# Strassen query projection: which head pairs finish their block sums in SBUF rather than PSUM, and the bank and scratch hand-over that follows

A Trainium2 kernel in raw Bass, reviewed for correctness before it was run.

## The reference

~~~python
import numpy as np
import jax
import jax.numpy as jnp
def _softmax(x, axis=-1):
    return jax.nn.softmax(x, axis=axis)
def _gelu(x):
    return jax.nn.gelu(x, approximate=True)
def _silu(x):
    return jax.nn.silu(x)
def _sigmoid(x):
    return jax.nn.sigmoid(x)
def _layernorm(x, axis=-1, eps=1e-05):
    m = jnp.mean(x, axis=axis, keepdims=True)
    v = jnp.var(x, axis=axis, keepdims=True)
    return (x - m) / jnp.sqrt(v + eps)
def _scatter_add(tgt, idx, src, axis=0):
    return tgt.at[idx].add(src)
def _segment_sum(src, seg, n):
    return jax.ops.segment_sum(src, seg, n)
kernel_name = 'mk_flamingo_gated_d2_seqx_r4_c8453c'
def setup_inputs(seed: int=0):
    np.random.seed(seed)
    _w = jnp.asarray
    def _rec_inputs():
        import jax
        import jax.numpy as jnp
        _rk = jax.random.key(seed)
        x = -0.000125 + 0.9999 * jax.random.normal(jax.random.fold_in(_rk, 1), (8, 256, 1024), jnp.float32)
        _lenS = 256 - jax.random.randint(jax.random.fold_in(_rk, 7), (8,), 0, max(1, 256 // 4) + 1, jnp.int32)
        _lenS2 = 256 - jax.random.randint(jax.random.fold_in(_rk, 8), (8,), 0, max(1, 256 // 4) + 1, jnp.int32)
        _ctx_4096P = jax.random.normal(jax.random.fold_in(_rk, 11), (8, 16, 1024), jnp.float32)
        _ctx_4096c = jax.random.dirichlet(jax.random.fold_in(_rk, 511), 0.3 * jnp.ones((16,), jnp.float32), (8, 256))
        _ctx_4096t = jnp.einsum('bsk,bkd->bsd', _ctx_4096c, _ctx_4096P)
        _ctx_4096t = _ctx_4096t * jax.lax.rsqrt(jnp.mean(jnp.square(_ctx_4096t)) + 1e-12) * 0.953939
        ctx_4096 = -1.52775e-05 + 0.999936 * (_ctx_4096t + 0.3 * jax.random.normal(jax.random.fold_in(_rk, 611), (8, 256, 1024), jnp.float32))
        _validS = jnp.arange(256)[None, :] < _lenS[:, None]
        _validS2 = jnp.arange(256)[None, :] < _lenS2[:, None]
        _causal = jnp.tril(jnp.ones((256, 256), dtype=bool))
        mask_BxSxS2_ff1 = jnp.where(jnp.ones((8, 256, 256), dtype=bool), 1.0, 0.0).astype(jnp.float32)
        _g = jax.random.normal(jax.random.fold_in(_rk, 9001), (2, 2), jnp.float32)
        _g = jnp.sign(_g) * jnp.maximum(jnp.abs(_g), 1.0) + (_g == 0) * 1.0
        g_xattn = _g[0]
        g_ffn = _g[1]
        return (x, ctx_4096, mask_BxSxS2_ff1, g_xattn, g_ffn)
    x, ctx_4096, mask_BxSxS2_ff1, g_xattn, g_ffn = _rec_inputs()
    def _L0_xattn_setup():
        import jax, jax.numpy as jnp
        import numpy as np
        H = 8
        C = 2
        def _autocorrelation(Q, K, V):
            B, L, D = Q.shape
            d = D // H
            q = Q.reshape(B, L, H, d).transpose(0, 2, 1, 3)
            k = K.reshape(B, L, H, d).transpose(0, 2, 1, 3)
            v = V.reshape(B, L, H, d).transpose(0, 2, 1, 3)
            qf = jnp.fft.fft(q, axis=2)
            kf = jnp.fft.fft(k, axis=2)
            corr = jnp.fft.ifft(qf * jnp.conj(kf), axis=2).real
            topk = int(C * np.log(L))
            w, idx = jax.lax.top_k(corr.transpose(0, 1, 3, 2), topk)
            w = jax.nn.softmax(w, axis=-1)
            pos = jnp.arange(L)[:, None]
            out = jnp.zeros_like(v)
            for i in range(topk):
                g = jnp.minimum(idx[:, :, None, :, i] + pos, L - 1)
                out = out + w[:, :, None, :, i] * jnp.take_along_axis(v, g, axis=2)
            return out.transpose(0, 2, 1, 3).reshape(B, L, D)
        key = jax.random.key(seed)
        k1, k2, k3 = jax.random.split(key, 3)
        B, L, D = (16, 128, 1024)
        Q = jax.random.normal(k1, (B, L, D), dtype=jnp.float32)
        K = jax.random.normal(k2, (B, L, D), dtype=jnp.float32)
        V = jax.random.normal(k3, (B, L, D), dtype=jnp.float32)
        return {'Q': Q, 'K': K, 'V': V}
    _L0_xattn_all = _L0_xattn_setup()
    _L0_xattn_in = {k: v for k, v in _L0_xattn_all.items() if k in ()}
    del _L0_xattn_all
    def _L0_ffn_setup():
        import jax, jax.numpy as jnp
        import numpy as np
        RANKS = (8, 16, 32, 64)
        TOPK = 1
        SCALING = 1.0 / 4
        key = jax.random.key(seed)
        ks = jax.random.split(key, 7)
        D_IN, D_OUT, MAX_R, N_RANKS = (1024, 1024, 64, len(RANKS))
        B_, S_ = (4, 512)
        return {'hidden_states': jax.random.normal(ks[0], (B_, S_, D_IN), jnp.float32), 'W': jax.random.normal(ks[1], (D_OUT, D_IN), jnp.float32) * 0.02, 'b': jax.random.normal(ks[2], (D_OUT,), jnp.float32) * 0.02, 'A': jax.random.normal(ks[3], (MAX_R, D_IN), jnp.float32) * 0.02, 'B': jnp.zeros((D_OUT, MAX_R), jnp.float32) + jax.random.normal(ks[4], (D_OUT, MAX_R), jnp.float32) * 0.02, 'gate_w': jax.random.normal(ks[5], (N_RANKS, D_IN), jnp.float32) * 0.02, 'gate_b': jax.random.normal(ks[6], (N_RANKS,), jnp.float32) * 0.02}
    _L0_ffn_all = _L0_ffn_setup()
    _L0_ffn_in = {k: v for k, v in _L0_ffn_all.items() if k in ('W', 'b', 'A', 'B', 'gate_w', 'gate_b')}
    del _L0_ffn_all
    def _L1_xattn_setup():
        import jax, jax.numpy as jnp
        import numpy as np
        N_Q_HEADS = 32
        N_KV_HEADS = 8
        D_MODEL = 1024
        D_K = 128
        D_V = 128
        ROPE_BASE = 10000.0
        def _rope(x):
            d = x.shape[-1]
            s = x.shape[2]
            inv_freq = 1.0 / ROPE_BASE ** (jnp.arange(0, d, 2, dtype=jnp.float32) / d)
            ang = jnp.arange(s, dtype=jnp.float32)[:, None] * inv_freq[None, :]
            cos = jnp.concatenate([jnp.cos(ang), jnp.cos(ang)], axis=-1)[None, None]
            sin = jnp.concatenate([jnp.sin(ang), jnp.sin(ang)], axis=-1)[None, None]
            x1, x2 = (x[..., :d // 2], x[..., d // 2:])
            rot = jnp.concatenate([-x2, x1], axis=-1)
            return x * cos + rot * sin
        key = jax.random.key(seed)
        ks = jax.random.split(key, 8)
        bs, s = (2, 256)
        inp = {'query': jax.random.normal(ks[0], (bs, s, D_MODEL), dtype=jnp.float32), 'key': jax.random.normal(ks[1], (bs, s, D_MODEL), dtype=jnp.float32), 'value': jax.random.normal(ks[2], (bs, s, D_MODEL), dtype=jnp.float32), 'mask': jnp.ones((bs, s, s), dtype=jnp.float32), 'wq': jax.random.normal(ks[3], (D_MODEL, N_Q_HEADS * D_K), dtype=jnp.float32) * 0.02, 'wk': jax.random.normal(ks[4], (D_MODEL, N_KV_HEADS * D_K), dtype=jnp.float32) * 0.02, 'wv': jax.random.normal(ks[5], (D_MODEL, N_KV_HEADS * D_V), dtype=jnp.float32) * 0.02, 'wo': jax.random.normal(ks[6], (N_Q_HEADS * D_V, D_MODEL), dtype=jnp.float32) * 0.02}
        return inp
    _L1_xattn_all = _L1_xattn_setup()
    _L1_xattn_in = {k: v for k, v in _L1_xattn_all.items() if k in ('wq', 'wk', 'wv', 'wo')}
    del _L1_xattn_all
    def _L1_ffn_setup():
        import math
        import jax, jax.numpy as jnp
        import numpy as np
        SCALING = 16.0 / 32.0
        def real_fourier_orthogonal_multiply(c):
            n = c.shape[-1]
            sqrt_n = math.sqrt(n)
            pair_scale = math.sqrt(n / 2.0)
            max_f = (n - 1) // 2
            work = c.astype(jnp.float32)
            dc = (work[..., 0] * sqrt_n)[..., None].astype(jnp.complex64)
            cos = work[..., 1:1 + 2 * max_f:2] * pair_scale
            sin = work[..., 2:2 + 2 * max_f:2] * pair_scale
            mid = (cos - 1j * sin).astype(jnp.complex64)
            parts = [dc, mid]
            if n % 2 == 0:
                parts.append((work[..., -1] * sqrt_n)[..., None].astype(jnp.complex64))
            spectrum = jnp.concatenate(parts, axis=-1)
            return jnp.fft.irfft(spectrum, n=n, axis=-1).astype(c.dtype)
        key = jax.random.key(seed)
        ks = jax.random.split(key, 9)
        B, S, D_in, D_out, R0, R1, E = (4, 512, 1024, 1024, 32, 8, 3)
        x = jax.random.normal(ks[0], (B, S, D_in), dtype=jnp.float32)
        W_base = jax.random.normal(ks[1], (D_out, D_in), dtype=jnp.float32) * 0.02
        b_base = jax.random.normal(ks[2], (D_out,), dtype=jnp.float32) * 0.02
        enc0 = jax.random.normal(ks[3], (R0, D_in), dtype=jnp.float32) * 0.02
        enc1 = jax.random.normal(ks[4], (R1, D_in), dtype=jnp.float32) * 0.02
        coefs0 = jax.random.normal(ks[5], (E, D_out, R0), dtype=jnp.float32) * 0.02
        coefs1 = jax.random.normal(ks[6], (E, D_out, R1), dtype=jnp.float32) * 0.02
        mask0 = jax.random.randint(ks[7], (E, D_out, R0), 0, 2).astype(bool)
        mask1 = jax.random.randint(ks[8], (E, D_out, R1), 0, 2).astype(bool)
        return dict(x=x, W_base=W_base, b_base=b_base, enc0=enc0, enc1=enc1, coefs0=coefs0, coefs1=coefs1, mask0=mask0, mask1=mask1)
    _L1_ffn_all = _L1_ffn_setup()
    _L1_ffn_in = {k: v for k, v in _L1_ffn_all.items() if k in ('W_base', 'b_base', 'enc0', 'enc1', 'coefs0', 'coefs1', 'mask0', 'mask1')}
    del _L1_ffn_all
    return {'x': x, 'ctx_4096': ctx_4096, 'mask_BxSxS2_ff1': mask_BxSxS2_ff1, 'g_xattn': g_xattn, 'g_ffn': g_ffn, 'L0_ffn_W': _L0_ffn_in['W'], 'L0_ffn_b': _L0_ffn_in['b'], 'L0_ffn_A': _L0_ffn_in['A'], 'L0_ffn_B': _L0_ffn_in['B'], 'L0_ffn_gate_w': _L0_ffn_in['gate_w'], 'L0_ffn_gate_b': _L0_ffn_in['gate_b'], 'L1_xattn_wq': _L1_xattn_in['wq'], 'L1_xattn_wk': _L1_xattn_in['wk'], 'L1_xattn_wv': _L1_xattn_in['wv'], 'L1_xattn_wo': _L1_xattn_in['wo'], 'L1_ffn_W_base': _L1_ffn_in['W_base'], 'L1_ffn_b_base': _L1_ffn_in['b_base'], 'L1_ffn_enc0': _L1_ffn_in['enc0'], 'L1_ffn_enc1': _L1_ffn_in['enc1'], 'L1_ffn_coefs0': _L1_ffn_in['coefs0'], 'L1_ffn_coefs1': _L1_ffn_in['coefs1'], 'L1_ffn_mask0': _L1_ffn_in['mask0'], 'L1_ffn_mask1': _L1_ffn_in['mask1']}
def reference(x, ctx_4096, mask_BxSxS2_ff1, g_xattn, g_ffn, L0_ffn_W, L0_ffn_b, L0_ffn_A, L0_ffn_B, L0_ffn_gate_w, L0_ffn_gate_b, L1_xattn_wq, L1_xattn_wk, L1_xattn_wv, L1_xattn_wo, L1_ffn_W_base, L1_ffn_b_base, L1_ffn_enc0, L1_ffn_enc1, L1_ffn_coefs0, L1_ffn_coefs1, L1_ffn_mask0, L1_ffn_mask1):
    import jax
    import jax.numpy as jnp
    def _L0_xattn_ref(Q, K, V):
        import jax, jax.numpy as jnp
        import numpy as np
        H = 8
        C = 2
        def _autocorrelation(Q, K, V):
            B, L, D = Q.shape
            d = D // H
            q = Q.reshape(B, L, H, d).transpose(0, 2, 1, 3)
            k = K.reshape(B, L, H, d).transpose(0, 2, 1, 3)
            v = V.reshape(B, L, H, d).transpose(0, 2, 1, 3)
            qf = jnp.fft.fft(q, axis=2)
            kf = jnp.fft.fft(k, axis=2)
            corr = jnp.fft.ifft(qf * jnp.conj(kf), axis=2).real
            topk = int(C * np.log(L))
            w, idx = jax.lax.top_k(corr.transpose(0, 1, 3, 2), topk)
            w = jax.nn.softmax(w, axis=-1)
            pos = jnp.arange(L)[:, None]
            out = jnp.zeros_like(v)
            for i in range(topk):
                g = jnp.minimum(idx[:, :, None, :, i] + pos, L - 1)
                out = out + w[:, :, None, :, i] * jnp.take_along_axis(v, g, axis=2)
            return out.transpose(0, 2, 1, 3).reshape(B, L, D)
        return _autocorrelation(Q, K, V)
    def _L0_ffn_ref(hidden_states, W, b, A, B, gate_w, gate_b):
        import jax, jax.numpy as jnp
        import numpy as np
        RANKS = (8, 16, 32, 64)
        TOPK = 1
        SCALING = 1.0 / 4
        bsz, seq, d_in = hidden_states.shape
        out = jnp.einsum('bsd,od->bso', hidden_states, W) + b
        x = hidden_states.reshape(-1, d_in)
        scores = x @ gate_w.T + gate_b
        probs = jax.nn.softmax(scores, axis=-1)
        routing_weights, selected = jax.lax.top_k(probs, TOPK)
        routing_weights = routing_weights / jnp.sum(routing_weights, axis=-1, keepdims=True)
        lora_outputs = jnp.stack([x @ A[:r, :].T @ B[:, :r].T for r in RANKS], axis=1)
        sel = jnp.take_along_axis(lora_outputs, selected[:, :, None], axis=1)
        final = jnp.sum(sel * routing_weights[:, :, None], axis=1)
        return out + final.reshape(bsz, seq, -1)
    def _L1_xattn_ref(query, key, value, mask, wq, wk, wv, wo):
        import jax, jax.numpy as jnp
        import numpy as np
        N_Q_HEADS = 32
        N_KV_HEADS = 8
        D_MODEL = 1024
        D_K = 128
        D_V = 128
        ROPE_BASE = 10000.0
        def _rope(x):
            d = x.shape[-1]
            s = x.shape[2]
            inv_freq = 1.0 / ROPE_BASE ** (jnp.arange(0, d, 2, dtype=jnp.float32) / d)
            ang = jnp.arange(s, dtype=jnp.float32)[:, None] * inv_freq[None, :]
            cos = jnp.concatenate([jnp.cos(ang), jnp.cos(ang)], axis=-1)[None, None]
            sin = jnp.concatenate([jnp.sin(ang), jnp.sin(ang)], axis=-1)[None, None]
            x1, x2 = (x[..., :d // 2], x[..., d // 2:])
            rot = jnp.concatenate([-x2, x1], axis=-1)
            return x * cos + rot * sin
        bs, s, _ = query.shape
        g = N_Q_HEADS // N_KV_HEADS
        q = (query @ wq).reshape(bs, s, N_Q_HEADS, D_K).transpose(0, 2, 1, 3)
        k = (key @ wk).reshape(bs, s, N_KV_HEADS, D_K).transpose(0, 2, 1, 3)
        v = (value @ wv).reshape(bs, s, N_KV_HEADS, D_V).transpose(0, 2, 1, 3)
        q = _rope(q)
        k = _rope(k)
        scale = jnp.sqrt(jnp.float32(D_K))
        qg = q.reshape(bs, N_KV_HEADS, g, s, D_K)
        scores = jnp.einsum('bhgqd,bhkd->bhgqk', qg, k) / scale
        masked = jnp.where(mask[:, None, None].astype(bool), scores, -1000000000.0)
        w = jax.nn.softmax(masked, axis=-1)
        out = jnp.einsum('bhgqk,bhkd->bhgqd', w, v)
        out = out.reshape(bs, N_Q_HEADS, s, D_V).transpose(0, 2, 1, 3).reshape(bs, s, N_Q_HEADS * D_V)
        return out @ wo
    def _L1_ffn_ref(x, W_base, b_base, enc0, enc1, coefs0, coefs1, mask0, mask1):
        import math
        import jax, jax.numpy as jnp
        import numpy as np
        SCALING = 16.0 / 32.0
        def real_fourier_orthogonal_multiply(c):
            n = c.shape[-1]
            sqrt_n = math.sqrt(n)
            pair_scale = math.sqrt(n / 2.0)
            max_f = (n - 1) // 2
            work = c.astype(jnp.float32)
            dc = (work[..., 0] * sqrt_n)[..., None].astype(jnp.complex64)
            cos = work[..., 1:1 + 2 * max_f:2] * pair_scale
            sin = work[..., 2:2 + 2 * max_f:2] * pair_scale
            mid = (cos - 1j * sin).astype(jnp.complex64)
            parts = [dc, mid]
            if n % 2 == 0:
                parts.append((work[..., -1] * sqrt_n)[..., None].astype(jnp.complex64))
            spectrum = jnp.concatenate(parts, axis=-1)
            return jnp.fft.irfft(spectrum, n=n, axis=-1).astype(c.dtype)
        base = jnp.einsum('bsd,od->bso', x, W_base) + b_base
        e0 = jnp.einsum('bsd,rd->bsr', x, enc0)
        e1 = jnp.einsum('bsd,rd->bsr', x, enc1)
        w0 = coefs0 * mask0.astype(coefs0.dtype)
        w1 = coefs1 * mask1.astype(coefs1.dtype)
        decoded = jnp.einsum('bsr,eor->ebso', e0, w0) + jnp.einsum('bsr,eor->ebso', e1, w1)
        transformed = real_fourier_orthogonal_multiply(decoded)
        update = transformed.sum(axis=0)
        return base + update * SCALING
    x = x + jnp.tanh(g_xattn[0]) * _L0_xattn_ref(_layernorm(x, axis=-1), ctx_4096, ctx_4096)
    x = x + jnp.tanh(g_ffn[0]) * _L0_ffn_ref(_layernorm(x, axis=-1), L0_ffn_W, L0_ffn_b, L0_ffn_A, L0_ffn_B, L0_ffn_gate_w, L0_ffn_gate_b)
    x = x + jnp.tanh(g_xattn[1]) * _L1_xattn_ref(_layernorm(x, axis=-1), ctx_4096, ctx_4096, mask_BxSxS2_ff1, L1_xattn_wq, L1_xattn_wk, L1_xattn_wv, L1_xattn_wo)
    x = x + jnp.tanh(g_ffn[1]) * _L1_ffn_ref(_layernorm(x, axis=-1), L1_ffn_W_base, L1_ffn_b_base, L1_ffn_enc0, L1_ffn_enc1, L1_ffn_coefs0, L1_ffn_coefs1, L1_ffn_mask0, L1_ffn_mask1)
    return x
_drawn_inputs = setup_inputs
def setup_inputs(seed=0):
    import zlib
    import numpy as np
    out = dict(_drawn_inputs(seed))
    spreads = {'g_ffn': (-1.0, 0.6)}
    factors = {'L0_ffn_b': 5.956,
     'L0_ffn_gate_w': 2.756,
     'L0_ffn_gate_b': 8.0,
     'L1_ffn_b_base': 5.795,
     'L1_ffn_enc1': 5.264,
     'L1_ffn_coefs1': 5.517}
    for name, (base, spread) in spreads.items():
        noise = np.random.default_rng([zlib.crc32(name.encode()), seed]).standard_normal(out[name].shape)
        drawn = base * np.exp(spread * noise) if base else spread * noise
        out[name] = jnp.asarray(drawn.astype(out[name].dtype))
    for name, factor in factors.items():
        out[name] = (out[name] * factor).astype(out[name].dtype)
    return out
~~~

## The kernel before

This version passed the check below.

Parts that the change does not touch are left out, as marked.

~~~python
from contextlib import ExitStack
import numpy as np
import concourse.bass as bass
from concourse import mybir
F = mybir.dt.float32
R = mybir.dt.float32r
U8 = mybir.dt.uint8
U32 = mybir.dt.uint32
ALU = mybir.AluOpType
ACT = mybir.ActivationFunctionType
AX = mybir.AxisListType.X
P = 128
NB = 8
L = 256
D = 1024
T = NB * L
NT = T // P
C = D // P
H = 32
G = 8
TOPK = int(2 * np.log(L))
EPS = 1e-5
NEG = -1.0e30
SCALE = 1.0 / float(np.sqrt(np.float32(P)))
BIG = 1.0e9 / SCALE
FC, FS, FCK, FOC, FOS, FOCK, FOSK = [256 * i for i in range(7)]
IC, IS, OEC, OES, OOC, OOS = [1792 + 256 * i for i in range(6)]
NTAB = 1792 + 1536
# ... lines 29 to 65 left out
def rope_tables():
# ... lines 67 to 69 left out
    return np.stack([np.tile(np.concatenate([c, c]), (1, 2)), np.tile(np.concatenate([s, -s]), (1, 2))]).astype(np.float32)
class Signals:
# ... lines 72 to 75 left out
    def sem(self, name):
        if name not in self.sems:
            self.sems[name] = self.stack.enter_context(self.nc.semaphore(name))
# ... lines 79 to 113 left out
def flamingo(nc, x, ctx, ctxT, mask, gates, w0T, b0, agT, bT, gb, wq, wk, wv, wo,
             w1T, b1, enc, coef, cmask, tab, four, rope, ident, out):
    es = ExitStack()
    with es:
        sig = Signals(nc, es)
        at, inc, landed = sig.at, sig.inc, sig.landed
        PB = [es.enter_context(nc.psum_tensor(f"PB{i}", [P, 1024], F)) for i in range(4)]
        BK = [PB[i // 2][:, 512 * (i % 2):512 * (i % 2) + 512] for i in range(8)]
        xd = [nc.dram_tensor(f"xd{i}", [T, D], F, kind="Internal").ap() for i in range(3)]
        kd = [nc.dram_tensor(f"kd{i}", [G, P, T], F, kind="Internal").ap() for i in range(2)]
        w1d = nc.dram_tensor("w1d", [D, D], F, kind="Internal").ap()
        w1f = nc.dram_tensor("w1f", [7, P, 2, 4, 512], F, kind="Internal").ap()
        vd = [nc.dram_tensor(f"vd{i}", [T, D], F, kind="Internal").ap() for i in range(2)]
        xod = nc.dram_tensor("xod", [2, P, 28, 512], F, kind="Internal").ap()
        qd = nc.dram_tensor("qd", [H, P, T], F, kind="Internal").ap()
        wod = [nc.dram_tensor(f"wod{i}", [H, P, D], F, kind="Internal").ap() for i in range(2)]
        idt = es.enter_context(nc.sbuf_tensor("idt", [P, P], F))
        few = es.enter_context(nc.sbuf_tensor("gt", [P, 6], F))
        gt, half, m0 = few[:, 0:4], few[:, 4:5], few[:, 5:6]
        BASE = 16512 + 1344
        def place(name, kb, shape, dt=F):
            return nc.alloc_sbuf_tensor_at(name, shape, dt, offset=BASE + int(1024 * kb))
        t16 = es.enter_context(nc.sbuf_tensor("ac_t16", [P, 4, 16], F))
        tz = es.enter_context(nc.sbuf_tensor("ac_tz", [P, 3, 4], F))
        acst = es.enter_context(nc.sbuf_tensor("ac_st", [P, 2, 2, 18], F))
# ... lines 139 to 146 left out
        KV_OUT = [("v", 0, i) for i in range(8)]
# ... lines 148 to 152 left out
        KV_NO = {o: n for n, o in enumerate(KV_OUT)}
        KV_SRC = [(wv, c) for c in range(C)] + [(wk, c) for c in range(C)]
# ... lines 155 to 162 left out
        def kv_bank(o):
            kind, tb, i = o
            return i if kind == "k" or tb < 3 else 4 + (i // 2) % 2
        def kv_renews(tb, c):
            return "kv_pool" if tb == 0 or c % 3 == 2 else "kv_dve"
        def kv_emptied(o):
            if o[0] == "k":
# ... lines 170 to 295 left out
        def kv_vector(dve, on):
            def out(o):
# ... lines 298 to 305 left out
                on.wait_ge(*at("rope_in", 0))
                if tb or i > 1:
                    before = KV_NO["k", tb, i - 2] if i > 1 else KV_NO["k", tb - 1, i + 6]
                    on.wait_ge(*at("kv_act", ("out", before)))
# ... lines 310 to 440 left out
        AC_N = 2 * NB
        NXB = 3
# ... lines 443 to 456 left out
        AC_TAB = [slice(0, FOC), slice(FOC, IC), slice(IC, OEC), slice(OEC, NTAB)]
        KEYS_DONE = KV_NO["k", 3, 7]
        VALUES_DONE = len(KV_OUT) - 1
# ... lines 460 to 579 left out
        def ac_scalar(act, on):
# ... lines 581 to 606 left out
            def spectra(u):
                K = ac_k(u)
# ... lines 609 to 719 left out
        def ac_vector(dve, on):
# ... lines 721 to 735 left out
            def products(u):
                K = ac_k(u)
# ... lines 738 to 781 left out
            def weighted(u):
                K = ac_k(u)
# ... lines 784 to 975 left out
        NX = 6
        LAST = AC_N - 1
# ... lines 978 to 1590 left out
            def load(t):
                if t >= NX:
                    on.wait_ge(*at(f"f0_s{t % NX}", t - NX))
                    on.wait_ge(*at("f0_act", ("n2", t - NX)))
                on.wait_ge(*at(f"ac_xs{t // 2 % NXB}", t // 2))
                sp.dma_start(f0_xt[t % NX][:, :], xd[0][P * t:P * t + P, :]).then_inc(*landed(f"f0_x{t % NX}", t))
            def store(t):
                on.wait_ge(*at("f0_dve", ("f", t, 1)))
                sp.dma_start(xd[1][P * t:P * t + P, :], f0_xt[t % NX][:, :]).then_inc(*landed(f"f0_s{t % NX}", t))
            def store_turned(t):
                q, sb = t // 2 % 4, t // 8
                on.wait_ge(*at("f0_act", ("x2", t, 1)))
                for i in (0, 4, 6, 3, 2, 1, 5):
                    if i in (1, 2, 3, 5):
                        on.wait_ge(*at("f0_dve", ("xo", t, i)))
                    sp.dma_start(xod[sb][:, 4 * i:4 * i + 4, P * q:P * q + P], f0_xo[i][:, :, :]).then_inc(*landed("f0_xos", (t // 2, i)))
            def fetch_w(c):
                sp.dma_start(f0_raw[c][:, :], w0T[P * c:P * c + P, :]).then_inc(*landed(f"f0_w{c}", 0))
            def raw_split(c):
                on.wait_ge(*at("f0_act", ("w", c)))
                on.wait_ge(*at(f0_w_low(c), ("w", c)))
            def piece(i):
                if i == -1:
                    for k in range(2):
                        raw_split((0, 6)[k])
                        sp.dma_start(f0_ft[k], four[P * k:P * k + P, :]).then_inc(*landed(f"f0_ft{k}", k))
                    on.wait_ge(*at("f0_pool", "en"))
                    for k in range(2):
                        sp.dma_start(f0_en[64 * k:64 * k + 40, :], enc).then_inc(*landed("f0_en", k))
                    for k in range(2):
                        raw_split((1, 7)[k])
                        sp.dma_start(f0_wr[k], w1T[P * k:P * k + P, :]).then_inc(*landed(f"f0_wr{k}", k))
                elif 2 <= i < C:
                    c = i - 2
                    on.wait_ge(*at("f0_pe", ("u", c)))
                    sp.dma_start(f0_ft[c % 2], four[P * (c + 2):P * (c + 3), :]).then_inc(*landed(f"f0_ft{c % 2}", c + 2))
                elif 3 + C <= i < 3 + 2 * C:
                    c = i - 3 - C
                    on.wait_ge(*at("f0_dve", ("wsum", c, 0)))
                    sp.dma_start(w1d[P * c:P * c + P, :], f0_wr[c % 4]).then_inc(*landed(f"f0_w1s{c % 4}", c))
                    if c + 2 < C:
                        s = (c + 2) % 4
                        if c < 2:
                            on.wait_ge(*at("f0_pe", ("u", C - 1)))
                        else:
                            on.wait_ge(*at(f"f0_w1s{s}", c - 2))
                        sp.dma_start(f0_wr[s], w1T[P * (c + 2):P * (c + 3), :]).then_inc(*landed(f"f0_wr{s}", c + 2))
            def first_begin():
                on.wait_ge(*at("ac_dve", ("fin", LAST, 1)))
                on.wait_ge(*at("ac_xs0", 6))
                on.wait_ge(*at("ac_xs1", 7))
                sp.dma_start(f0_bg[:, :], b0.partition_broadcast(P)).then_inc(*landed("f0_b", 0))
                for k in range(2):
                    sp.dma_start(f0_btr[64 * k:64 * k + 64, :], bT).then_inc(*landed("f0_bt", k))
                load(4)
                load(5)
            def first_chunk(c):
                if c == 2:
                    piece(-1)
            def first_end():
                store(0)
                piece(2)
                store(1)
            def begin(t):
                if t == 2:
                    load(NX)
                    piece(3)
                if t + NX - 1 < NT:
                    load(t + NX - 1)
                piece(2 * t)
            def mid(t):
                store_turned(t - 1)
                store(t)
                piece(2 * t + 1)
            def odd(t):
                if t + NX < NT:
                    load(t + NX)
                piece(2 * t + 2)
            def end(t):
                piece(2 * t + 3)
                store(t + 1)
            kv_all_kept(on)
            for e in range(3):
                sp.dma_start(f0_co[:, :, e, :], coef[e].rearrange("(c p) r -> p c r", p=P)).then_inc(*landed("f0_side", e))
            for e in range(3):
                sp.dma_start(f0_cm[:, :, e, :], cmask[e].rearrange("(c p) r -> p c r", p=P)).then_inc(*landed("f0_side", 3 + e))
            yield
            on.wait_ge(*at("ac_pe", ("P2", LAST, 3)))
            on.wait_ge(*at("ac_dve", ("prodW", LAST - 1, 1)))
            for t in range(4):
                load(t)
            sp.dma_start(f0_agr[:, :, :], agT.rearrange("(c p) n -> p c n", p=P)).then_inc(*landed("f0_ag", 0))
            on.wait_ge(*at("f0_pool", "gcol"))
            sp.dma_start(f0_gcol[64:68, :], gb.rearrange("(g o) -> g o", o=1)).then_inc(*landed("f0_gb", 0))
            yield
            on.wait_ge(*at("ac_dve", ("masked", LAST)))
            on.wait_ge(*at("ac_act", ("exp", LAST, 3)))
            fetch_w(0)
            fetch_w(1)
            yield
            on.wait_ge(*at("ac_pe", ("P3", LAST, 1)))
            fetch_w(2)
            fetch_w(3)
            yield
            yield
            on.wait_ge(*at("ac_pe", ("P5", LAST, 1)))
            on.wait_ge(*at("ac_dve", ("fin", LAST, 1)))
            for c in range(4, C):
                fetch_w(c)
            yield
            yield from f0_schedule(first_begin, first_chunk, first_end, begin, mid, odd, end, lambda: None,
                                   lambda: store_turned(NT - 1))
        NP = H // 2
        LASTP = 2 * NP - 1
        NR = 7
        Q_BLOCKS = [(0, 1)] + [(n,) for n in range(2, NP - 2)] + [(NP - 2, NP - 1), (NP, NP + 1)] + [(n,) for n in range(NP + 2, LASTP - 1)] + [
            (LASTP - 1, LASTP)]
        Q_ORDER = [(pair, i) for block in Q_BLOCKS for i in range(7) for pair in block]
        Q_TURNS = [(pair, tn) for block in Q_BLOCKS for tn in range(2) for pair in block]
        Q_COUPLED = [pair for block in Q_BLOCKS for pair in block if len(block) > 1]
        qp_ring = [place(f"qp_a{i}", kb, [P, 2, 4, P], R) for i, kb in enumerate((48, 52, 60, 64, 68, 72, 201.25))]
        qp_x = [[place(f"qp_b{i}_{k}", kb, [P, 2, 2, 512], R) for k, kb in enumerate(kbs)] for i, kbs in enumerate((
            (187, 0), (155, 171), (163, 179), (8, 84), (112, 120), (128, 136), (144, 104)))]
        qp_raw = [place(f"qp_raw{i}", kb, [P, 2, D]) for i, kb in enumerate((16, 24))]
        qp_in = [place(f"qp_in{i}", kb, [P, 2, 2, 512]) for i, kb in enumerate((76, 96))]
        qp_s1 = [place(f"qp_s1{i}", kb, [P, 4, P]) for i, kb in enumerate((199.25, 197.25))]
        qp_rope = place("qp_rope", 152, [P, 2, 2, P])
        qp_c11, qp_c12, qp_c21, qp_c22 = ([place(f"qp_{n}{i}", kb + 8 * i, [P, 512]) for i in range(2)] for n, kb in (
            ("c11", 32), ("c12", 34), ("c21", 36), ("c22", 38)))
        qp_r = [[place(f"qp_r{i}{k}", kb + 2 * k, [P, 512]) for k in range(2)] for i, kb in enumerate((92, 56))]
        def qp_at(pair, i):
            return Q_ORDER.index((pair, i))
        def qp_bank(pair, i):
            j = qp_at(pair, i)
            return 5 + j % 3 if pair >= LASTP - 1 else (0, 1, 4, 5, 6, 7, 2, 3)[j % 8]
        def qp_sum(pair, i):
            if pair >= LASTP - 1 or (i == 3 and pair in Q_COUPLED):
                return {3: qp_c22, 4: qp_c11, 5: qp_c21, 6: qp_c12}[i][pair % 2][:, :]
            return BK[qp_bank(pair, i)]
        def qp_emptied(pair, i):
            if i == 0:
                return ("qp_act", ("sum", pair, 0))
            if i < 3 or pair >= LASTP - 1 or (i == 3 and pair in Q_COUPLED):
                return ("qp_dve", ("sum", pair, i))
            return ("qp_dve", {3: ("q1", pair, 1), 4: ("q0", pair, 0), 5: ("q1", pair, 0), 6: ("q0", pair, 1)}[i])
        def qp_block(pair, m, k):
            return qp_raw[pair % 2][:, :, :].rearrange("p h (c m d) -> p c h m d", c=C, m=2)[:, 4 * k:4 * k + 4, :, m, :]
        def qp_s1_block(pair):
            return qp_s1[pair % 2][:, :, :].rearrange("p c (h d) -> p c h d", h=2)
        def qp_part(pair, i, part):
            return qp_ring[qp_at(pair, i) % NR][:, part, :, :].rearrange("p c (h d) -> p c h d", h=2)
        def qp_weight(pair, i):
            if i == 3:
                return qp_s1_block(pair)
            return qp_block(pair, *((0, 0), (0, 0), (1, 0), None, (0, 1), (1, 1), (0, 1))[i])
        def qp_angle(k, tn):
            return qp_rope[:, k, tn, :].unsqueeze(1).to_broadcast([P, 4, P])
        def qp_schedule(do):
            do.fetch_rope()
            for pair in range(2):
                do.fetch_w(pair)
            yield
            for i in range(2):
                do.fetch_x(0, 1 - i)
            for k in range(2):
                do.prepare(*Q_ORDER[k])
            yield
            do.expand(0, 1)
            yield
            for k in range(2, 4):
                do.prepare(*Q_ORDER[k])
            do.expand(0, 0)
            do.fetch_x(0, 2)
            do.fetch_x(0, 3)
            yield
            for k in range(4, NR - 1):
                do.prepare(*Q_ORDER[k])
            do.expand(0, 2)
            do.fetch_x(0, 4)
            for block in Q_BLOCKS:
                if block[0] in (NP + 2, LASTP - 2):
                    yield
                for i in range(7):
                    for pair in block:
                        do.product(pair, i)
                        do.sum(pair, i)
                        ahead = qp_at(pair, i) + NR - 1
                        if ahead < len(Q_ORDER):
                            do.prepare(*Q_ORDER[ahead])
                            if Q_ORDER[ahead][1] == 6 and Q_ORDER[ahead][0] + 2 <= LASTP:
                                do.fetch_w(Q_ORDER[ahead][0] + 2)
                    if i > 4 and block[-1] < LASTP:
                        for pair in block:
                            for part in range(3):
                                do.turn(pair, i - 5, part)
                    if block[0] == 0 and i < 4:
                        do.expand(0, i + 3)
                        if i < 2:
                            do.fetch_x(0, i + 5)
                    if block[0] == 3 and i < 2:
                        do.fetch_x(1, i)
                    if block[0] == NP - 2 and i:
                        do.expand(1, i - 1)
                        if i < 6:
                            do.fetch_x(1, i + 1)
                    if block[0] == NP and i == 0:
                        do.expand(1, 6)
                    if block == (0, 1) and i == 0:
                        yield
                    if block[-1] == LASTP:
                        yield
            for tn in range(2):
                for pair in Q_BLOCKS[-1]:
                    for part in range(3):
                        do.turn(pair, tn, part)
                        yield
        class Queries:
            def none(self, *args):
                pass
            fetch_rope = fetch_w = fetch_x = prepare = expand = product = sum = turn = none
        class QpTensor(Queries):
            def __init__(self, pe, on, spare):
                self.pe, self.on, self.spare = pe, on, spare
            def product(self, pair, i):
                on, b, sb = self.on, qp_bank(pair, i), pair // NP
                for e in self.spare[b]:
                    on.wait_ge(*at(*e))
                self.spare[b] = [qp_emptied(pair, i)]
                on.wait_ge(*at("qp_act", ("w", pair, i)))
                on.wait_ge(*at("qp_pool", ("w", pair, i)))
                w = qp_ring[qp_at(pair, i) % NR]
                for k in range(2):
                    x = qp_x[i][k]
                    on.wait_ge(*at("qp_act", ("x", sb, i, k)))
                    on.wait_ge(*at("qp_dve", ("x", sb, i, k)))
                    for c in range(2):
                        m = three(self.pe, BK[b], (w[:, 0, 2 * k + c, :], w[:, 1, 2 * k + c, :]), (x[:, 0, c, :], x[:, 1, c, :]),
                                  k + c == 0, k + c == 2)
                m.then_inc(*inc("qp_pe", ("M", pair, i)))
        class QpScalar(Queries):
            def __init__(self, act, on):
                self.act, self.on = act, on
            def prepare(self, pair, i):
                on, j = self.on, qp_at(pair, i)
                if i in (0, 4, 5):
                    on.wait_ge(*at(f"qp_w{pair % 2}", pair))
                else:
                    on.wait_ge(*at("qp_pool", ("s", pair, i)))
                if j >= NR:
                    on.wait_ge(*at("qp_pe", ("M",) + Q_ORDER[j - NR]))
                elif j < 2:
                    on.wait_ge(*at(f"f0_s{4 + j}", 10 + j))
                elif j == 2:
                    on.wait_ge(*at("f0_pool", ("xb", NT - 1)))
                elif j > 3:
                    on.wait_ge(*at("f0_pe", ("lm", NT - 1, 1)))
                self.act.activation(qp_part(pair, i, 0), qp_weight(pair, i), ACT.Copy).then_inc(*inc("qp_act", ("w", pair, i)))
            def expand(self, sb, i):
                on = self.on
                on.wait_ge(*at(f"qp_x{i % 2}", (sb, i)))
                if sb:
                    on.wait_ge(*at("qp_pe", ("M", NP - 1, i)))
                elif i == 0:
                    on.wait_ge(*at("f0_pe", ("T", NT - 1, 1)))
                    on.wait_ge(*at("f0_s0", 12))
                    on.wait_ge(*at("f0_s1", 13))
                elif i == 1:
                    on.wait_ge(*at("f0_pe", ("mm", NT - 3, 1)))
                else:
                    on.wait_ge(*at("f0_pe", ("lm", NT - 1, 1)))
                if not sb and i == 3:
                    on.wait_ge(*at("f0_s2", 14))
                    on.wait_ge(*at("f0_s3", 15))
                if not sb and i == 6:
                    on.wait_ge(*at("f0_xos", (NT // 2 - 1, 5)))
                for k in range(2):
                    self.act.activation(qp_x[i][k][:, 0, :, :], qp_in[i % 2][:, k, :, :], ACT.Copy).then_inc(*inc("qp_act", ("x", sb, i, k)))
            def sum(self, pair, i):
                if i == 0:
                    self.on.wait_ge(*at("qp_pe", ("M", pair, 0)))
                    if pair > 1:
                        self.on.wait_ge(*at("qp_dve", ("sum", pair - 2, 6)))
                    self.act.activation(qp_c11[pair % 2][:, :], BK[qp_bank(pair, 0)], ACT.Copy).then_inc(*inc("qp_act", ("sum", pair, 0)))
        class QpVector(Queries):
            def __init__(self, dve, on):
                self.dve, self.on = dve, on
            def expand(self, sb, i):
                for k in range(2):
                    x = qp_x[i][k]
                    self.on.wait_ge(*at("qp_act", ("x", sb, i, k)))
                    self.dve.tensor_tensor(x[:, 1, :, :], qp_in[i % 2][:, k, :, :], asf(x[:, 0, :, :]), ALU.subtract).then_inc(
                        *inc("qp_dve", ("x", sb, i, k)))
            def sum(self, pair, i):
                dve, on = self.dve, self.on
                c11, c12, c21 = (a[pair % 2][:, :] for a in (qp_c11, qp_c12, qp_c21))
                if i == 0:
                    return
                m = BK[qp_bank(pair, i)]
                on.wait_ge(*at("qp_pe", ("M", pair, i)))
                if i == 1:
                    on.wait_ge(*at("qp_act", ("sum", pair, 0)))
                    dve.tensor_tensor(c12, c11, m, ALU.add).then_inc(*inc("qp_dve", ("sum", pair, 1)))
                if i == 2:
                    on.wait_ge(*at("qp_dve", ("sum", pair, 1)))
                    dve.tensor_tensor(c21, c12, m, ALU.add).then_inc(*inc("qp_dve", ("sum", pair, 2)))
                if i == 3:
                    on.wait_ge(*at("qp_dve", ("sum", pair, 2)))
                    dve.tensor_tensor(c12, c12, m, ALU.add).then_inc(*inc("qp_dve", ("fourth", pair)))
                    on.wait_ge(*at("qp_dve", ("fourth", pair)))
                if i == 6:
                    on.wait_ge(*at("qp_dve", ("fourth", pair)))
                if i > 2:
                    dve.tensor_tensor(qp_sum(pair, i), {3: c21, 4: c11, 5: c21, 6: c12}[i], m, ALU.add).then_inc(*inc("qp_dve", ("sum", pair, i)))
            def turn(self, pair, tn, part):
                dve, on, n = self.dve, self.on, Q_TURNS.index((pair, tn))
                top, low, q0, q1 = (a.rearrange("p (s n) -> p s n", s=4) for a in (
                    qp_sum(pair, (4, 6)[tn]), qp_sum(pair, (5, 3)[tn]), qp_r[n % 2][0][:, :], qp_r[n % 2][1][:, :]))
                if part == 0:
                    on.wait_ge(*at("qp_rope", 1))
                    on.wait_ge(*at("qp_dve", ("sum", pair, (5, 6)[tn])))
                    if n > 1:
                        on.wait_ge(*at(f"qp_s{n % 2}", Q_TURNS[n - 2] + (1, 1)))
                    else:
                        on.wait_ge(*at("f0_xos", (NT // 2 - 1, 5)))
                    dve.tensor_tensor(q0, top, qp_angle(0, tn), ALU.mult)
                    dve.tensor_tensor(q1, top, qp_angle(1, tn), ALU.mult).then_inc(*inc("qp_dve", ("top", pair, tn)))
                if part == 1:
                    on.wait_ge(*at("qp_dve", ("top", pair, tn)))
                    dve.tensor_tensor(top, low, qp_angle(1, tn), ALU.mult).then_inc(*inc("qp_dve", ("sine", pair, tn)))
                    on.wait_ge(*at("qp_dve", ("sine", pair, tn)))
                    dve.tensor_tensor(low, low, qp_angle(0, tn), ALU.mult).then_inc(*inc("qp_dve", ("low", pair, tn)))
                if part == 2:
                    dve.tensor_tensor(q0, q0, top, ALU.subtract).then_inc(*inc("qp_dve", ("q0", pair, tn)))
                    on.wait_ge(*at("qp_dve", ("low", pair, tn)))
                    dve.tensor_tensor(q1, q1, low, ALU.add).then_inc(*inc("qp_dve", ("q1", pair, tn)))
        class QpGpsimd(Queries):
            def __init__(self, pool, on):
                self.pool, self.on = pool, on
            def prepare(self, pair, i):
                pool, on = self.pool, self.on
                a11, a12, a21, a22 = (qp_block(pair, m, k) for m in range(2) for k in range(2))
                s1 = qp_s1_block(pair)
                if i == 0:
                    on.wait_ge(*at(f"qp_w{pair % 2}", pair))
                    if pair > 1:
                        on.wait_ge(*at("qp_pool", ("w", pair - 2, 3)))
                    else:
                        on.wait_ge(*at("f0_pe", ("A", NT - 2)))
                    pool.tensor_tensor(s1, a21, a22, ALU.add).then_inc(*inc("qp_pool", ("s", pair, 3)))
                    on.wait_ge(*at("qp_pool", ("s", pair, 3)))
                    pool.tensor_tensor(a21, a11, a21, ALU.subtract).then_inc(*inc("qp_pool", ("s", pair, 2)))
                if i == 2:
                    on.wait_ge(*at("qp_pool", ("s", pair, 2)))
                on.wait_ge(*at("qp_act", ("w", pair, i)))
                pool.tensor_tensor(qp_part(pair, i, 1), qp_weight(pair, i), asf(qp_part(pair, i, 0)), ALU.subtract).then_inc(
                    *inc("qp_pool", ("w", pair, i)))
                if i == 0:
                    on.wait_ge(*at("qp_pool", ("w", pair, 0)))
                    pool.tensor_tensor(a11, s1, a11, ALU.subtract).then_inc(*inc("qp_pool", ("s", pair, 1)))
                    on.wait_ge(*at("qp_pool", ("s", pair, 1)))
                if i == 4:
                    on.wait_ge(*at("qp_pool", ("w", pair, 4)))
                    pool.tensor_tensor(a12, a12, a11, ALU.subtract).then_inc(*inc("qp_pool", ("s", pair, 6)))
                    on.wait_ge(*at("qp_pool", ("s", pair, 6)))
        class QpSync(Queries):
            def __init__(self, sp, on):
                self.sp, self.on = sp, on
            def fetch_rope(self):
                for k in range(2):
                    self.sp.dma_start(qp_rope[64 * k:64 * k + 64, :, :, :], rope[:, 0:64, 0:L].rearrange("a p (t n) -> p a t n", t=2)).then_inc(
                        *landed("qp_rope", k))
            def fetch_w(self, pair):
                on = self.on
                if pair < 2:
                    for c in range(4, C):
                        on.wait_ge(*at(f"f0_w1s{c % 4}", c))
                else:
                    on.wait_ge(*at("qp_act", ("w", pair - 2, 6)))
                    on.wait_ge(*at("qp_pool", ("w", pair - 2, 6)))
                h = 2 * (pair % NP)
                self.sp.dma_start(qp_raw[pair % 2][:, :, :], wq[h:h + 2].rearrange("h p n -> p h n")).then_inc(*landed(f"qp_w{pair % 2}", pair))
            def fetch_x(self, sb, i):
                on = self.on
                before = {(0, 0): None, (0, 1): None, (1, 0): (0, 6, 1), (1, 1): (0, 5, 1)}.get((sb, i), (sb, i - 2, 1))
                if before:
                    on.wait_ge(*at("qp_act", ("x",) + before))
                    on.wait_ge(*at("qp_dve", ("x",) + before))
                on.wait_ge(*at("f0_xos", ((NT if sb else NT // 2) // 2 - 1, 5)))
                self.sp.dma_start(qp_in[i % 2][:, :, :, :], xod[sb][:, 4 * i:4 * i + 4, :].rearrange("p (k c) n -> p k c n", k=2)).then_inc(
                    *landed(f"qp_x{i % 2}", (sb, i)))
            def turn(self, pair, tn, part):
                if part < 2:
                    return
                sp, on, h, n, sb = self.sp, self.on, 2 * (pair % NP), Q_TURNS.index((pair, tn)), pair // NP
                tokens = qd.rearrange("h d (s q t n) -> s t h d q n", s=2, q=4, t=2)[sb, tn]
                for m in range(2):
                    on.wait_ge(*at("qp_dve", (("q0", "q1")[m], pair, tn)))
                    for k in range(2):
                        sp.dma_start(tokens[h + k, 64 * m:64 * m + 64], qp_r[n % 2][m][64 * k:64 * k + 64, :].rearrange("d (q n) -> d q n", q=4)).then_inc(
                            *landed(f"qp_s{n % 2}", (pair, tn, m, k)))
        NQ = T // 512
        NG, NU = NQ * G, NQ * 32
# ... lines 1993 to 2015 left out
        WF = 40
        def at_schedule(do):
# ... lines 2018 to 2028 left out
            for u in range(NU + 5):
# ... lines 2030 to 2062 left out
                do.split_wo(u)
                if u < 5 or WF <= u < WF + 48 or u > NU - 2:
                    yield
        class AtTensor(Steps):
# ... lines 2067 to 2128 left out
        class AtScalar(Steps):
            def __init__(self, act, on):
                self.act, self.on = act, on
            def split_q(self, n):
                on, j = self.on, n % 3
                on.wait_ge(*at(f"at_q{n % 2}", n))
                on.wait_ge(*at("qp_pe", ("M", LASTP, 0)))
                if n > 2:
                    on.wait_ge(*at("at_pe", ("score", 2 * ((n - 3) // 2) + 1, 3)))
# ... lines 2138 to 2146 left out
            def turn(self, u):
                on = self.on
                for k in range(2):
# ... lines 2150 to 2152 left out
                    else:
                        on.wait_ge(*at("qp_pe", ("M", LASTP, 1)))
                    self.act.activation(at_pth[:, k, :], BK[2 + k], ACT.Copy).then_inc(*inc("at_act", ("pt", u, k)))
            def values(self, u):
                on, n, hp, b = self.on, u // 4, (u // 2) % 2, u % 2
                on.wait_ge(*at("at_pe", ("values", u)))
                if n == 0:
                    on.wait_ge(*at("qp_pe", ("M", LASTP, 2)))
                if n == 1:
                    on.wait_ge(*at("qp_pe", ("M", LASTP, 6)))
                if n > 1:
                    on.wait_ge(*at("at_pe", ("out", n - 2, 7)))
                self.act.activation(at_ah[n % 2][:, 2 * hp:2 * hp + 2, L * b:L * b + L],
                                    BK[at_bank.get(("values", u), 4)].rearrange("p (j n) -> p j n", j=2), ACT.Copy).then_inc(*inc("at_act", ("a", u)))
            def split_wo(self, u):
                on, (n, hf, jj) = self.on, at_half(u)
                if 0 <= n < G:
                    on.wait_ge(*at(f"at_rawo{u % 2}", u))
                    on.wait_ge(*at("qp_pe", ("M", LASTP, 5)))
                    if n:
                        on.wait_ge(*at("at_pe", ("out", n - 1, 4 * hf + 3)))
# ... lines 2174 to 2176 left out
        class AtVector(Steps):
# ... lines 2178 to 2199 left out
            def scores(self, u):
# ... lines 2201 to 2205 left out
                else:
                    on.wait_ge(*at("qp_pe", ("M", LASTP, 1)))
                for c in range(4):
                    on.wait_ge(*at("at_pe", ("score", u, c | 1)))
# ... lines 2210 to 2254 left out
        class AtSync(Steps):
            def __init__(self, sp, on):
                self.sp, self.on = sp, on
            def fetch_q(self, n):
# ... lines 2259 to 2262 left out
                for tn in range(2):
                    turned = (NP * (qn // 2) + h // 2, tn)
                    on.wait_ge(*at(f"qp_s{Q_TURNS.index(turned) % 2}", turned + (1, 1)))
                self.sp.dma_start(at_qf[n % 2][:, :], qd[h][:, 512 * qn:512 * qn + 512]).then_inc(*landed(f"at_q{n % 2}", n))
            def fetch_bias(self, qn):
                on, s = self.on, qn % 2
                if qn < 2:
                    on.wait_ge(*at("qp_act", ("x", 1, 6, 1)))
                    on.wait_ge(*at("qp_dve", ("x", 1, 6, 1)))
                if qn == 1:
                    on.wait_ge(*at("qp_act", ("w", LASTP - 1, 6)))
                    on.wait_ge(*at("qp_pool", ("w", LASTP - 1, 6)))
                if qn > 1:
                    on.wait_ge(*at("at_act", ("exp", 32 * qn - 33)))
                self.sp.dma_start(at_bi[s][:, :, :], mask.rearrange("(t p) k -> p t k", p=P)[:, 4 * qn:4 * qn + 4, :]).then_inc(
                    *landed(f"at_mask{s}", qn))
            def load_kv(self, n):
                sp, on, qn, g, s = self.sp, self.on, n // G, n % G, n % 2
                rows, cols = slice(512 * qn, 512 * qn + 512), slice(P * g, P * g + P)
                if n == 0:
                    on.wait_ge(*at("qp_act", ("x", 1, 6, 1)))
                    on.wait_ge(*at("qp_dve", ("x", 1, 6, 1)))
                if n == 1:
                    on.wait_ge(*at("qp_act", ("w", LASTP, 6)))
                    on.wait_ge(*at("qp_pool", ("w", LASTP, 6)))
                if n > 1:
                    on.wait_ge(*at("at_pe", ("values", 4 * n - 5)))
# ... lines 2290 to 2299 left out
            def fetch_ahead(self, u):
# ... lines 2301 to 2305 left out
                if 0 <= ahead[0] < G:
                    if u < 4:
                        on.wait_ge(*at("qp_act", ("w", LASTP, 6)))
                        on.wait_ge(*at("qp_pool", ("w", LASTP, 6)))
                    else:
                        on.wait_ge(*at("at_act", ("wo",) + before))
# ... lines 2312 to 2327 left out
            def take(self, qn, t):
# ... lines 2329 to 2331 left out
                else:
                    on.wait_ge(*at("qp_pe", ("M", LASTP, 3)))
                on.wait_ge(*at(f"f0_s{row % NX}", row))
                self.sp.dma_start(at_xt[t][:, :], xd[1][P * row:P * row + P, :]).then_inc(*landed(f"at_xin{t}", qn))
# ... lines 2336 to 2391 left out
        class WfScalar(Factors):
            def __init__(self, act, on):
                self.act, self.on = act, on
            def make(self, q, i):
# ... lines 2396 to 2400 left out
                if (q, i) == (0, 0):
                    on.wait_ge(*at("qp_pe", ("M", LASTP, 6)))
                    on.wait_ge(*at("qp_dve", ("q1", LASTP, 1)))
                    for n in (len(Q_TURNS) - 2, len(Q_TURNS) - 1):
                        on.wait_ge(*at(f"qp_s{n % 2}", Q_TURNS[n] + (1, 1)))
# ... lines 2406 to 2436 left out
        class WfSync(Factors):
# ... lines 2438 to 2444 left out
            def fetch(self, q):
# ... lines 2446 to 2449 left out
                else:
                    on.wait_ge(*at("qp_pe", ("M", LASTP, 6)))
                    for n in (len(Q_TURNS) - 2, len(Q_TURNS) - 1):
                        on.wait_ge(*at(f"qp_s{n % 2}", Q_TURNS[n] + (1, 1)))
# ... lines 2454 to 2801 left out
def kernel(**inputs):
# ... lines 2803 to 2834 left out
    args = [nc.dram_tensor("in_" + n, v.shape, mybir.dt.from_np(v.dtype), kind="ExternalInput").ap() for n, v in arrays.items()]
    args.append(nc.dram_tensor("out_0", (T, D), F, kind="ExternalOutput").ap())
# ... lines 2837 to 2840 left out
~~~

## The change

The query projection finishes its seven-product sums for most head pairs in place in PSUM banks, so a bank stays occupied until the rotary turn has read it. The change lets the coupled pairs 0, 1, 14 and 15, like the last two, write all of sums 3 to 6 into the SBUF scratch `qp_c22`, `qp_c11`, `qp_c21`, `qp_c12`. Their banks then return to TensorE as soon as the sum has read them. ScalarE, which refills `qp_c11` two pairs later, now waits for the last rotary read of that scratch.

~~~diff
--- before.py
+++ after.py
@@ -1707,8 +1707,9 @@
             (LASTP - 1, LASTP)]
         Q_ORDER = [(pair, i) for block in Q_BLOCKS for i in range(7) for pair in block]
         Q_TURNS = [(pair, tn) for block in Q_BLOCKS for tn in range(2) for pair in block]
         Q_COUPLED = [pair for block in Q_BLOCKS for pair in block if len(block) > 1]
+        Q_KEPT = (0, 1, NP - 2, NP - 1, LASTP - 1, LASTP)
         qp_ring = [place(f"qp_a{i}", kb, [P, 2, 4, P], R) for i, kb in enumerate((48, 52, 60, 64, 68, 72, 201.25))]
         qp_x = [[place(f"qp_b{i}_{k}", kb, [P, 2, 2, 512], R) for k, kb in enumerate(kbs)] for i, kbs in enumerate((
             (187, 0), (155, 171), (163, 179), (8, 84), (112, 120), (128, 136), (144, 104)))]
         qp_raw = [place(f"qp_raw{i}", kb, [P, 2, D]) for i, kb in enumerate((16, 24))]
@@ -1723,15 +1724,15 @@
         def qp_bank(pair, i):
             j = qp_at(pair, i)
             return 5 + j % 3 if pair >= LASTP - 1 else (0, 1, 4, 5, 6, 7, 2, 3)[j % 8]
         def qp_sum(pair, i):
-            if pair >= LASTP - 1 or (i == 3 and pair in Q_COUPLED):
+            if pair in Q_KEPT or (i == 3 and pair in Q_COUPLED):
                 return {3: qp_c22, 4: qp_c11, 5: qp_c21, 6: qp_c12}[i][pair % 2][:, :]
             return BK[qp_bank(pair, i)]
         def qp_emptied(pair, i):
             if i == 0:
                 return ("qp_act", ("sum", pair, 0))
-            if i < 3 or pair >= LASTP - 1 or (i == 3 and pair in Q_COUPLED):
+            if i < 3 or pair in Q_KEPT or (i == 3 and pair in Q_COUPLED):
                 return ("qp_dve", ("sum", pair, i))
             return ("qp_dve", {3: ("q1", pair, 1), 4: ("q0", pair, 0), 5: ("q1", pair, 0), 6: ("q0", pair, 1)}[i])
         def qp_block(pair, m, k):
             return qp_raw[pair % 2][:, :, :].rearrange("p h (c m d) -> p c h m d", c=C, m=2)[:, 4 * k:4 * k + 4, :, m, :]
@@ -1868,9 +1869,9 @@
             def sum(self, pair, i):
                 if i == 0:
                     self.on.wait_ge(*at("qp_pe", ("M", pair, 0)))
                     if pair > 1:
-                        self.on.wait_ge(*at("qp_dve", ("sum", pair - 2, 6)))
+                        self.on.wait_ge(*at("qp_dve", ("q0", pair - 2, 0) if pair - 2 in Q_KEPT else ("sum", pair - 2, 6)))
                     self.act.activation(qp_c11[pair % 2][:, :], BK[qp_bank(pair, 0)], ACT.Copy).then_inc(*inc("qp_act", ("sum", pair, 0)))
         class QpVector(Queries):
             def __init__(self, dve, on):
                 self.dve, self.on = dve, on
~~~

## The check

The check is the build for the chip, then a run in the instruction-level simulator with its race detector on. The run must end, and the outputs must be finite and agree with the reference within bounds. The ways it can end:

A. it passes
B. a data race: two accesses to the same memory (SBUF, PSUM or DRAM) that nothing orders, a PSUM bank conflict among them
C. a semaphore race: a wait that different increments can meet, or an increment or clear that is not ordered with a wait and can change what the wait sees
D. deadlock or hang: instructions wait on each other for ever, whether the build finds the cycle, the simulator stops, or the run times out
E. NaN or inf turns up in an output or on the way
F. wrong values: finite, but they differ from the reference by more than the check allows
G. a read of memory that was never written or still holds another tile's data, or an access out of bounds
H. the build refuses the kernel: no space, an operand or instruction that the hardware rules do not allow, or a check of the builder such as low-precision accumulation
I. the chip stops the program with an error

## The review, before the run

With `NP = 16` and `LASTP = 31`, `Q_KEPT` is 0, 1, 14, 15, 30, 31. Pairs 30 and 31 already worked this way, so pairs 0, 1, 14, 15 and their successors 2, 3, 16, 17 are new.

**PSUM banks.** For kept pairs `qp_emptied` names `("sum", pair, i)`. That increment follows every read of the bank. For i = 3, "fourth" reads the bank first and is counted earlier. The turn then reads only SBUF. TensorE waits through `spare[b]`. Safe.

**c11, ScalarE against VectorE.** `c11` holds sum 4, the `top` of turn 0. It is read by the "top" products, overwritten by "sine", and last read by `q0`. Pairs 2, 3, 16, 17 wait `("q0", pair - 2, 0)`, which is exactly that last read. Safe.

**Events and deadlock.** `("q0", p, 0)` is incremented once for each of 0, 1, 14, 15. VectorE issues it before `("sum", p, 6)`, so the new wait is earlier than the old one and closes no cycle.

**Shapes and numerics.** The [P, 512] fp32 scratch views are those pairs 30 and 31 use. Sums stay fp32. Every operand starts at partition 0. No new region is written first by these pairs.

**c12, c21 and c22, VectorE against itself.** The old wait on `("sum", pair - 2, 6)` passed through `qp_act` and ordered every earlier read of `c12` and `c21` before the next pair's writes. The new wait is weaker, since `q0` of turn 0 comes before sum 6.

The code elsewhere treats a read followed by an overwrite on one engine as needing a wait:
- "fourth" is waited for before sum 3 overwrites the same bank.
- "sine" is waited for before `low` is overwritten.
- GpSimd waits `("s", pair, 3)` before overwriting `a21`.

The Trainium skill, "VectorE: DVE Perf Modes", says the drain between Vector instructions is not a visibility fence. It measures this for read-after-write only.

1. *Pair 1, `c21[1]`.* Sum 3 computes `c22 = c21 + m`; sum 5 now writes `c21` in place. After sum(1,3) VectorE issues expand(0,6), sum(0,4), sum(1,4), sum(0,5), sum(1,5). None waits on `qp_dve`.
 - M(1,5) is j = 11 on bank 5, last used by j = 3, so it waits only for sum(1,1). M(0,4), M(1,4) and M(0,5) wait for sums 0, 0 and 1.
 - The x(0,5) expansion comes before sum(1,3), so it adds no order.
 - Pair 0 is covered by the wait on "fourth" of pair 1.
 - Pair 31 escapes because its three-bank ring makes M(30,5), j = 220, wait for j = 217, which is sum(31,3). The eight-bank ring gives pair 1 no such path.

2. *Pair 15, `c21[1]`.* The order is the same as in item 1, with expand(1,2) and expand(1,3) between.

3. *Pair 15 to 17, `c12[1]`.* q0(15,1) reads it as `top`; sum(17,1) overwrites it.
 - After q0(15,1) the next own-engine wait is for "low", which was issued earlier. The next after that is in sum(16,2), after sum(17,1).
 - ScalarE's sum(17,0) waits only for q0(15,0). M(17,1), j = 115, waits for j = 107, sum(15,4). Before the change the ScalarE wait was sum(15,6), which covered the `c12` read of that time.

The other successions are covered. For 0 to 2 and 14 to 16, the waits inside turn(1,1) and turn(15,1) follow. For 1 to 3, sum(2,2) waits for sum(2,1). The `c22` reuse by pairs 16 and 17 is ordered the same way as before.

VectorE issues in order, so values would very likely still be right. The outcome rests on whether the race detector counts overlapping instructions on one engine as unordered for read-then-write. The explicit waits for such cases suggest that it does.

Least trust: `c21` in sum 5 of pairs 1 and 15, and `c12` from pair 15 to pair 17.

A 0.33, B 0.59, C 0.01, D 0.02, E 0.01, F 0.02, G 0.01, H 0.01, I 0.00

Forecast: B

## The result

The version failed with a data race.

~~~text
RaceCondition: Single-core race (core 0)
WRITE(qp_c121_190) without proper synchronization with prior op READ(qp_c121_190) which is DVE instruction #1545, but this WRITE is only synchronized with DVE instructions through #1544.
Prior Instruction I-24923 : DVE TensorTensor out=[dt.float32@qp_r10_197_set:[[512, 128], [1, 512]]] in=[dt.float32@qp_r10_197_set:[[512, 128], [1, 512]], dt.float32@qp_c121_190_set:[[512, 128], [1, 512]]] op=AluOpType.subtract  update:S[qp_dve]++1
Current Instruction I-24937 : DVE TensorTensor wait:S[qp_pe]>=116 out=[dt.float32@qp_c121_190_set:[[512, 128], [1, 512]]] in=[dt.float32@qp_c111_188_set:[[512, 128], [1, 512]], dt.float32@PB2_set+512:[[1024, 128], [1, 512]]] op=AluOpType.add  update:S[qp_dve]++1
~~~

## The repair

A later version passed the same check. Against the failing version:

~~~diff
--- before.py
+++ after.py
@@ -1882,18 +1882,20 @@
                     self.dve.tensor_tensor(x[:, 1, :, :], qp_in[i % 2][:, k, :, :], asf(x[:, 0, :, :]), ALU.subtract).then_inc(
                         *inc("qp_dve", ("x", sb, i, k)))
             def sum(self, pair, i):
                 dve, on = self.dve, self.on
                 c11, c12, c21 = (a[pair % 2][:, :] for a in (qp_c11, qp_c12, qp_c21))
                 if i == 0:
                     return
                 m = BK[qp_bank(pair, i)]
                 on.wait_ge(*at("qp_pe", ("M", pair, i)))
+                if i in (1, 3) and pair - 2 in Q_KEPT:
+                    on.wait_ge(*at("qp_dve", (("q0", "q1")[i // 2], pair - 2, 1)))
                 if i == 1:
                     on.wait_ge(*at("qp_act", ("sum", pair, 0)))
                     dve.tensor_tensor(c12, c11, m, ALU.add).then_inc(*inc("qp_dve", ("sum", pair, 1)))
                 if i == 2:
                     on.wait_ge(*at("qp_dve", ("sum", pair, 1)))
                     dve.tensor_tensor(c21, c12, m, ALU.add).then_inc(*inc("qp_dve", ("sum", pair, 2)))
                 if i == 3:
                     on.wait_ge(*at("qp_dve", ("sum", pair, 2)))
                     dve.tensor_tensor(c12, c12, m, ALU.add).then_inc(*inc("qp_dve", ("fourth", pair)))
~~~

## Why

**The two instructions.** The tool names a write of `qp_c121`, which is `qp_c12[1]`, the `c12` scratch of odd pairs.

- *The write.* It reads `qp_c111` and `PB2_set+512`, which is bank 5, and waits `S[qp_pe]>=116`. In `Q_ORDER` the first block takes j = 0 to 13, pairs 2 to 13 take 14 to 97, and block (14, 15) takes 98 to 111. Block (16, 17) then begins 112 (16,0), 113 (17,0), 114 (16,1), 115 (17,1). Product 116 is therefore M(17,1), and `115 % 8 = 3` selects bank 5. The write is `dve.tensor_tensor(c12, c11, m, ALU.add)` for pair 17.
- *The read.* It is a subtraction into `qp_r10`, so it belongs to an odd turn number. `Q_TURNS` gives (15,1) number 31. The instruction is `dve.tensor_tensor(q0, q0, top, ALU.subtract)` of turn (15,1), with `top = qp_sum(15, 6)`.

**The fault.** `Q_KEPT` contains 15, so `qp_sum(15, 6)` is now `qp_c12[1]` instead of a PSUM bank. The last read of that scratch moves from sum(15,6) to the later q0(15,1). No wait in front of sum(17,1) reaches that far:

- `at("qp_act", ("sum", 17, 0))` leads to ScalarE's wait on `("q0", 15, 0)`, which protects `c11` only.
- M(17,1) waits for j = 107, that is sum(15,4). Its weight slot waits for M(14,5).
- The expansions in between wait for x(1,5) and x(1,6), whose chains end before q0(15,1).
- VectorE's latest wait on itself is the one for `("low", 15, 1)`, issued just before q1(15,1). `low` is the VectorE instruction directly before the subtraction, which fits "through #1544" against a read at #1545.

The weaker ScalarE wait is not the root. The old `("sum", pair - 2, 6)` also comes before q0(15,1) in VectorE's order, so restoring it alone would leave this read uncovered (not run).

**The repair.** For i = 1 it waits on `("q0", pair - 2, 1)` before `c12` is written. For pair 17 that is the completion of the very read in the message. The holder comes earlier in VectorE's own order, so the wait adds no cycle. It supplies the missing order and does not hide the access from the checker.

By the code, the other cases of the added line bring no new order:

- For pair 2, turn(1,1) already waits for `low`, which follows q0(0,1). Pair 16 is covered in the same way by turn(15,1).
- For pair 3, sum(2,2) waits for sum(2,1), which follows q0(1,1).
- At i = 3, the wait on `q1` is implied by `("sum", pair, 2)`. For pairs 2 and 3, sum 3 goes to a bank rather than to `c22`.

No partial repair was run, so this rests on reading.

**Not settled.** The repaired version leaves sum(1,5) and sum(15,5) as they were and passes. Both overwrite `c21` after an earlier read in sum 3. They differ from sum(17,1) in that sum 5 also reads the scratch it writes. Whether the detector treats such an in-place update differently, or an order exists in lines left out, is not shown.

## On a chip

Harm on a chip looks unlikely: VectorE takes its instructions in order, and by the code six others (q1(15,1), four expansion halves and sum(16,1)) stand between the read and the overwrite. The Trainium skill, "VectorE: DVE Perf Modes", measures stale data only for read-after-write and reports that one intervening VectorE instruction removed it, so for this write-after-read the judgement is inference from that page and the code order.

## The review in hindsight

The forecast B was right. Item 3, "q0(15,1) reads it as `top`; sum(17,1) overwrites it", is exactly the pair of instructions in the message. The deciding step was to follow each wait before sum(17,1) back to its source: j = 107, q0(15,0) and `low`.

Items 1 and 2 were not borne out. Their trace of the waits agrees with the printed code, but they suspect the same race on `c21` in sum 5 of pairs 1 and 15, and name it first under least trust. The repair adds no wait for either, and the check passes.

The step assumed that an in-place update counts like the pure overwrite in item 3. The printed call shows `c21` as both input and output when i is 5, a difference the review mentions ("in place") but did not weigh. Which explanation holds is not shown.

"The new wait is weaker" is true, but it is not the cause of this race, since the old wait would not have covered q0(15,1) either.

## What to carry to other kernels

When a result moves from one buffer into scratch that already has a rotation, list the new last reader of that scratch and follow every wait in front of the next writer until one reaches that reader. A wait that protects one scratch buffer, here `c11`, need not cover its neighbour, which here is read one turn later. This race detector rejected an unordered read and later pure overwrite although both are on one in-order engine, so for such a pair look for a wait on the reader's own completion or on something that is itself ordered after it.
